# A change to a kernel

A Trainium2 kernel in Tile for eight cores. Each change is traced through the code before it is run; then its result is given, and at the end why.

## The inputs

From the reference program:

~~~python
kernel_name = 'mk_decoder_preln_d1_seqx_r4_de38f0'
~~~

The reference program's inputs, by name, type and shape, before any split over the cores:

~~~text
x: bfloat16 [2, 1024, 256]
ctx_768: bfloat16 [2, 64, 192]
L0_attn_Wq: bfloat16 [256, 256]
L0_attn_Wk: bfloat16 [256, 256]
L0_attn_Wv: bfloat16 [256, 256]
L0_attn_Wo: bfloat16 [256, 256]
L0_attn_W_down_kv: bfloat16 [256, 64]
L0_attn_W_up_k: bfloat16 [64, 256]
L0_attn_W_up_v: bfloat16 [64, 256]
L0_xattn_q_w: bfloat16 [256, 256]
L0_xattn_q_b: bfloat16 [256]
L0_xattn_kv_w: bfloat16 [192, 512]
L0_xattn_kv_b: bfloat16 [512]
L0_xattn_proj_w: bfloat16 [256, 256]
L0_xattn_proj_b: bfloat16 [256]
L0_ffn_Wr: bfloat16 [256, 16]
L0_ffn_Wg: bfloat16 [16, 256, 128]
L0_ffn_Wu: bfloat16 [16, 256, 128]
L0_ffn_Wd: bfloat16 [16, 128, 256]
L0_ffn_Sg: bfloat16 [256, 256]
L0_ffn_Su: bfloat16 [256, 256]
L0_ffn_Sd: bfloat16 [256, 256]
~~~

## The kernel

This version passes the check below.

~~~python
import ml_dtypes
import numpy as np
import concourse.bass as bass
from concourse import mybir
from concourse.libnrt import PhysicalAddress, get_dma_mask_from_physical, logical_to_physical_core_id
ACT = mybir.ActivationFunctionType
ALU = mybir.AluOpType
AX = mybir.AxisListType
F32 = mybir.dt.float32
BF = mybir.dt.bfloat16
F16 = mybir.dt.float16
U32 = mybir.dt.uint32
RATE = 0.01 * 0.01
SHIFT = 30.0
EPS = 1e-5
def input_shard_spec():
    return {"x": ("core_a", None, None), "ctx_768": ("core_a", None, None)}
def _tables():
    j = np.arange(1024, dtype=np.float64)
    f = np.zeros((4, 128, 1160), np.float64)
    for r in range(4):
        up = (j + 256 * r < 1024).astype(np.float64)
        up[:256] = 1.0
        plus = up * np.exp(-RATE * j)
        minus = (1 - up) * np.exp(RATE * (j - 1024))
        cols = np.r_[0:256, 392:1160]
        f[r, :64, cols] = plus[:, None]
        f[r, 64:, cols] = minus[:, None]
        f[r, 64:, 256:384] = np.exp(RATE * j[:128])
        f[r, :, 384:392] = (1.0 / (plus + minus)).reshape(8, 128).T
    i = np.arange(256, dtype=np.float64)
    sg = np.exp(RATE * np.stack([i, -i])) / 16.0
    g = np.repeat(sg, 64, axis=0)
    k = np.arange(128)
    small = np.zeros((128, 154))
    small[:, 0:128] = np.minimum(1.0, np.exp(2 * RATE * (k[:, None] - k[None, :])))
    small[k, 128 + k // 16] = 1
    small[k, 136 + k // 64] = 1
    small[:, 138:154] = np.arange(16)
    sel = np.zeros((128, 8, 2, 64))
    for h in range(16):
        sel[h, h // 2, h % 2, :] = -1
    f32 = lambda a, *s: np.ascontiguousarray(a.reshape(*s), dtype=np.float32)
    return (
        f32(f, 512, 1160),
        f32(g, 128, 256),
        f32(small, 128, 154),
        np.ascontiguousarray(sel.reshape(128, 1024)).astype(ml_dtypes.bfloat16),
        np.eye(128, dtype=np.float16),
        np.eye(128).astype(ml_dtypes.bfloat16),
    )
def kernel(tc, ins, outs):
    nc = tc.nc
    out = outs[0]
    V, S, G, T, SP = nc.vector, nc.scalar, nc.gpsimd, nc.tensor, nc.sync
    ftab, gtab, stab, selt, idt, idbt = [
        nc.inline_tensor(a, name=f"tab{n}") for n, a in enumerate(_tables())
    ]
    from contextlib import ExitStack
    with ExitStack() as es:
        cp = es.enter_context(tc.tile_pool(name="const", bufs=1))
        wp = es.enter_context(tc.tile_pool(name="work", bufs=2))
        pp_ = es.enter_context(tc.tile_pool(name="probs", bufs=4))
        ps_s = es.enter_context(tc.tile_pool(name="ps_s", bufs=2, space=bass.MemoryType.PSUM))
        ps_o = es.enter_context(tc.tile_pool(name="ps_o", bufs=1, space=bass.MemoryType.PSUM))
        ps_m = es.enter_context(tc.tile_pool(name="ps_m", bufs=2, space=bass.MemoryType.PSUM))
        def ctile(shape, dt, name):
            return cp.tile(shape, dt, name=name, tag=name)
        def mps(shape, dt=F32):
            return ps_m.tile(shape, dt, name="mps", tag="mps")
        x = ins["x"]
        pid = SP.partition_id()
        r4 = SP.snap(pid % 4)
        xr = [ctile([128, 2, 256], BF, f"xr{p}") for p in range(4)]
        def load_x(p):
            SP.dma_start(
                out=xr[p][:],
                in_=x[0, bass.ds(((r4 + p) % 4) * 256, 256), :].rearrange("(t p) d -> p t d", p=128),
            )
        def load(eng, shape, src, name, dt=BF):
            t = ctile(shape, dt, name)
            eng.dma_start(out=t[:], in_=src)
            return t
        wupk = ctile([128, 256], BF, "wupk")
        wupv = ctile([128, 256], BF, "wupv")
        fac = ctile([128, 1160], F32, "fac")
        load_x(0)
        ident = load(S, [128, 128], idt[:, :], "ident", F16)
        S.dma_start(out=wupk[0:64, :], in_=ins["L0_attn_W_up_k"][:, :])
        wq = load(S, [128, 2, 256], ins["L0_attn_Wq"].rearrange("(p j) n -> p j n", j=2), "wq")
        wk = load(S, [128, 2, 256], ins["L0_attn_Wk"].rearrange("(p j) n -> p j n", j=2), "wk")
        wv = load(S, [128, 2, 256], ins["L0_attn_Wv"].rearrange("(p j) n -> p j n", j=2), "wv")
        wd_ = load(S, [128, 2, 64], ins["L0_attn_W_down_kv"].rearrange("(m p) c -> p m c", p=128), "wdn")
        small = load(SP, [128, 154], stab[:, :], "small", F32)
        mt, mk, mv_, iota = small[:, 0:128], small[:, 128:136], small[:, 136:138], small[:, 138:154]
        gt = load(SP, [128, 256], gtab[:, :], "gt", F32)
        SP.dma_start(out=fac[:, 0:392], in_=ftab[bass.ds(r4 * 128, 128), 0:392])
        SP.dma_start(out=wupv[0:64, :], in_=ins["L0_attn_W_up_v"][:, :])
        SP.dma_start(out=wupv[64:128, :], in_=ins["L0_attn_W_up_v"][:, :])
        for p in range(1, 4):
            load_x(p)
        SP.dma_start(out=fac[:, 392:1160], in_=ftab[bass.ds(r4 * 128, 128), 392:1160])
        identb = load(SP, [128, 128], idbt[:, :], "identb", BF)
        ctx = load(SP, [64, 192], ins["ctx_768"][0], "ctx")
        kvw = ctile([128, 2, 512], BF, "kvw")
        SP.dma_start(out=kvw[:, 0, :], in_=ins["L0_xattn_kv_w"][0:128, :])
        SP.dma_start(out=kvw[0:64, 1, :], in_=ins["L0_xattn_kv_w"][128:192, :])
        brow = ctile([128, 4, 256], BF, "brow")
        wo = load(SP, [128, 2, 256], ins["L0_attn_Wo"].rearrange("(c p) n -> p c n", p=128), "wo")
        qw = load(SP, [128, 2, 256], ins["L0_xattn_q_w"].rearrange("(p j) n -> p j n", j=2), "qw")
        pw = load(SP, [128, 2, 256], ins["L0_xattn_proj_w"].rearrange("(c p) n -> p c n", p=128), "pw")
        sel = load(SP, [128, 8, 128], selt.rearrange("p (a b) -> p a b", a=8), "sel", BF)
        wr = load(SP, [128, 2, 16], ins["L0_ffn_Wr"].rearrange("(p j) e -> p j e", j=2), "wr")
        sgw = load(SP, [128, 2, 256], ins["L0_ffn_Sg"].rearrange("(p j) n -> p j n", j=2), "sgw")
        suw = load(SP, [128, 2, 256], ins["L0_ffn_Su"].rearrange("(p j) n -> p j n", j=2), "suw")
        sdw = load(SP, [128, 2, 256], ins["L0_ffn_Sd"].rearrange("(c p) n -> p c n", p=128), "sdw")
        wg, wu, wd = [], [], []
        for q in range(4):
            es4 = slice(4 * q, 4 * q + 4)
            wg.append(load(SP, [128, 4, 2, 128], ins["L0_ffn_Wg"][es4].rearrange("e (p j) n -> p e j n", j=2), f"wg{q}"))
            wu.append(load(SP, [128, 4, 2, 128], ins["L0_ffn_Wu"][es4].rearrange("e (p j) n -> p e j n", j=2), f"wu{q}"))
            wd.append(load(SP, [128, 4, 256], ins["L0_ffn_Wd"][es4].rearrange("e f n -> f e n"), f"wd{q}"))
        mhalf = ctile([128, 2], F32, "mhalf")
        V.memset(mhalf[:], -0.5)
        warm = ctile([128, 2], F32, "warm")
        V.memset(warm[:], 1.0)
        G.tensor_tensor(out=warm[:], in0=warm[:], in1=mhalf[:], op=ALU.pow)
        V.memset(wupk[64:128, :], 0.0)
        vaug = ctile([128, 8, 16, 17], F16, "vaug")
        V.memset(vaug[:, :, :, 16:17], 1.0)
        zer = ctile([128, 272], F16, "zer")
        V.memset(zer[:], 0.0)
        upT = mps([128, 2, 64])
        for c in range(2):
            T.matmul(upT[:, c, :], wupk[:, c * 128 : (c + 1) * 128], ident[:, 0:64])
        bd = ctile([128, 2, 8, 64], F16, "bd")
        for c in range(2):
            V.tensor_tensor(out=bd[:, c], in0=upT[:, c, :].unsqueeze(1).to_broadcast([128, 8, 64]), in1=mk.unsqueeze(2).to_broadcast([128, 8, 64]), op=ALU.mult)
        wqT = ctile([128, 2, 2, 128], F16, "wqT")
        tp = mps([128, 2, 2, 128])
        for c in range(2):
            for j in range(2):
                T.matmul(tp[:, c, j, :], wq[:, j, c * 128 : (c + 1) * 128], ident[:])
        S.copy(out=wqT[:], in_=tp[:])
        wkvT = ctile([128, 2, 2, 128], F16, "wkvT")
        tp = mps([128, 2, 2, 128])
        for m in range(2):
            for j in range(2):
                T.matmul(tp[:, m, j, :], wk[:, j, m * 128 : (m + 1) * 128], ident[:], start=True, stop=False)
                T.matmul(tp[:, m, j, :], wv[:, j, m * 128 : (m + 1) * 128], ident[:], start=False, stop=True)
        S.copy(out=wkvT[:], in_=tp[:])
        mq = ctile([128, 2, 2, 8, 2, 64], F16, "mq")
        for c in range(2):
            mp = ps_s.tile([128, 2, 512], F32, name="s", tag="s")
            for j in range(2):
                T.matmul(mp[:, j, :], wqT[:, c, j, :], bd[:, c].rearrange("p h c -> p (h c)"))
            for j in range(2):
                (V.tensor_copy if j else S.copy)(out=mq[:, j, c, :, 0, :], in_=mp[:, j, :].rearrange("p (h c) -> p h c", c=64))
                V.tensor_copy(out=mq[:, j, c, :, 1, :], in_=mq[:, j, c, :, 0, :])
        wkd = ctile([128, 2, 2, 64], F16, "wkd")
        wps = mps([128, 2, 64])
        for j in range(2):
            for m in range(2):
                T.matmul(wps[:, j, :], wkvT[:, m, j, :], wd_[:, m, :], start=(m == 0), stop=(m == 1))
        S.copy(out=wkd[:], in_=wps[:].unsqueeze(2).to_broadcast([128, 2, 2, 64]))
        def layernorm_T(src, n, eng, tag):
            st = wp.tile([128, n, 6], F32, name="st", tag="st" + tag)
            mv = wp.tile([128, n, 2], F32, name="mvv", tag="mvv" + tag)
            for i in range(n):
                V.bn_stats(out=st[:, i, :], in_=src[i])
            for i in range(n):
                V.bn_aggr(out=mv[:, i, :], in_=st[:, i, :])
            ve = wp.tile([128, n], F32, name="ve", tag="ve" + tag)
            V.tensor_scalar(out=ve[:], in0=mv[:, :, 1], scalar1=EPS, scalar2=None, op0=ALU.add)
            rs = wp.tile([128, n], F32, name="rs", tag="rs" + tag)
            G.tensor_tensor(out=rs[:], in0=ve[:], in1=mhalf[:, 0:n], op=ALU.pow)
            xh = wp.tile([128, n, 256], F16, name="xh", tag="xh" + tag)
            for i in range(n):
                V.tensor_scalar(out=xh[:, i, :], in0=src[i], scalar1=mv[:, i, 0:1], scalar2=rs[:, i : i + 1], op0=ALU.subtract, op1=ALU.mult)
            tp = mps([128, 2, n * 128], F16)
            for i in range(n):
                for j in range(2):
                    T.transpose(tp[:, j, i * 128 : (i + 1) * 128], xh[:, i, :].rearrange("p (d j) -> p j d", j=2)[:, j, :], ident[:])
            return tp
        xT = [ctile([128, 2, 256], F16, f"xT{p}") for p in range(4)]
        lat = [ctile([128, 256], F16, f"lat{p}") for p in range(4)]
        latb = ctile([128, 128], F16, "latb")
        qa = [ctile([128, 16, 128], F16, f"qa{t}") for t in range(2)]
        def make_q(t):
            for g in range(4):
                qp = mps([128, 4, 128])
                for hh in range(4):
                    h = 4 * g + hh
                    for j in range(2):
                        T.matmul(qp[:, hh, :], mq[:, j, h // 8, h % 8].rearrange("p a c -> p (a c)"), xT[0][:, j, t * 128 : (t + 1) * 128], start=(j == 0), stop=(j == 1))
                V.tensor_tensor(out=qa[t][:, 4 * g : 4 * g + 4, :], in0=qp[:], in1=gt[:, t * 128 : (t + 1) * 128].unsqueeze(1).to_broadcast([128, 4, 128]), op=ALU.mult)
        def make_kv(p):
            tp = layernorm_T([xr[p][:, 0, :], xr[p][:, 1, :]], 2, V, "a")
            if p == 0:
                S.copy(out=xT[p][:, 0, :], in_=tp[:, 0, :])
                V.tensor_copy(out=xT[p][:, 1, :], in_=tp[:, 1, :])
            else:
                V.tensor_copy(out=xT[p][:], in_=tp[:])
            lp = mps([128, 256])
            for j in range(2):
                T.matmul(lp[:], wkd[:, j].rearrange("p a c -> p (a c)"), xT[p][:, j, :], start=(j == 0), stop=(j == 1))
            c0 = 0 if p == 0 else 392 + (p - 1) * 256
            V.tensor_tensor(out=lat[p][:], in0=lp[:], in1=fac[:, c0 : c0 + 256], op=ALU.mult)
            if p == 0:
                make_q(0)
                V.tensor_tensor(out=latb[:], in0=lp[:, 0:128], in1=fac[:, 256:384], op=ALU.mult)
            vp = mps([128, 2, 256])
            for t in range(2):
                T.matmul(vp[:, t, :], lat[p][:, t * 128 : (t + 1) * 128], wupv[:])
            for t in range(2):
                kt = 2 * p + t
                V.tensor_scalar(out=vaug[:, kt, :, 0:16], in0=vp[:, t, :].rearrange("p (h d) -> p h d", d=16), scalar1=fac[:, 384 + kt : 385 + kt], scalar2=None, op0=ALU.mult)
        o_ps = {}
        def open_o(t):
            o = ps_o.tile([128, 16, 17], F32, name=f"o{t}", tag=f"o{t}")
            T.matmul(o[:].rearrange("p h d -> p (h d)"), zer[:, 0:128], zer[:], start=True, stop=False, skip_group_check=True)
            o_ps[t] = o
        def attn(t, kt, last):
            for half in range(2):
                s = ps_s.tile([128, 2, 512], F32, name="s", tag="s")
                for gi in range(2):
                    g = 2 * half + gi
                    lhs = latb[:] if (t == 1 and kt == 0) else lat[kt // 2][:, (kt % 2) * 128 : (kt % 2) * 128 + 128]
                    T.matmul(s[:, gi, :], lhs, qa[t][:, 4 * g : 4 * g + 4, :].rearrange("p h q -> p (h q)"))
                src = s[:].rearrange("p a n -> p (a n)")
                if kt == t:
                    sd = wp.tile([128, 1024], F32, name="sd", tag="sd")
                    V.tensor_tensor(out=sd[:].rearrange("p (h q) -> p h q", q=128), in0=s[:].rearrange("p a (h q) -> p (a h) q", q=128), in1=mt.unsqueeze(1).to_broadcast([128, 8, 128]), op=ALU.mult)
                    src = sd[:]
                pr = pp_.tile([128, 8, 128], BF, name="pr", tag="pr")
                S.activation(out=pr[:].rearrange("p h q -> p (h q)"), in_=src, func=ACT.Exp, bias=-SHIFT)
                for hh in range(8):
                    h = half * 8 + hh
                    T.matmul(o_ps[t][:, h, :], pr[:, hh, :], vaug[:, kt, h, :], start=False, stop=last, skip_group_check=True)
        def normalise(o, t, name):
            rl = wp.tile([128, 16], F32, name="rl", tag="rl")
            V.reciprocal(out=rl[:], in_=o[:, :, 16])
            on = wp.tile([128, 256], F16, name="on", tag="on")
            V.tensor_tensor(out=on[:].rearrange("p (h d) -> p h d", d=16), in0=o[:, :, 0:16], in1=rl[:].unsqueeze(2).to_broadcast([128, 16, 16]), op=ALU.mult)
            tp = mps([128, 2, 128], F16)
            for c in range(2):
                T.transpose(tp[:, c, :], on[:, c * 128 : (c + 1) * 128], ident[:])
            oT = wp.tile([128, 2, 128], F16, name="oT", tag="oT")
            V.tensor_copy(out=oT[:], in_=tp[:])
            return oT
        kbd = ctile([128, 2, 512], F16, "kbd")
        vbd = ctile([128, 8, 34], F16, "vbd")
        brow_ld = [(0, ins["L0_xattn_q_b"][:].unsqueeze(0)), (1, ins["L0_xattn_kv_b"][0:256].unsqueeze(0)), (2, ins["L0_xattn_kv_b"][256:512].unsqueeze(0)), (3, ins["L0_xattn_proj_b"][:].unsqueeze(0))]
        mpad = [ctile([128, 128], BF, f"mpad{t}") for t in range(2)]
        ones = ctile([128, 128], F16, "ones")
        cT = ctile([128, 2, 2, 64], BF, "cT")
        def more_consts():
            G.memset(kvw[64:128, 1, :], 0.0)
            G.memset(brow[:], 0.0)
            for i, src in brow_ld:
                SP.dma_start(out=brow[0:1, i, :], in_=src)
            G.memset(ones[:], 1.0)
            G.memset(cT[:], 0.0)
            for t in range(2):
                G.memset(mpad[t][:], 0.0)
        def cross_prep():
            ctp = mps([128, 2, 64], BF)
            T.transpose(ctp[:, 0, :], ctx[:, 0:128], identb[0:64, 0:64])
            T.transpose(ctp[0:64, 1, :], ctx[:, 128:192], identb[0:64, 0:64])
            V.tensor_copy(out=cT[:, 0, :, :], in_=ctp[:, 0, :].unsqueeze(1).to_broadcast([128, 2, 64]))
            V.tensor_copy(out=cT[0:64, 1, :, :], in_=ctp[0:64, 1, :].unsqueeze(1).to_broadcast([64, 2, 64]))
            for gg in range(2):
                kp = mps([128, 64])
                for c in range(2):
                    T.matmul(kp[:], kvw[:, c, gg * 128 : (gg + 1) * 128], cT[:, c, 0, :], start=(c == 0), stop=False)
                T.matmul(kp[:], brow[:, 1, gg * 128 : (gg + 1) * 128], ones[:, 0:64], start=False, stop=True)
                V.tensor_tensor(out=kbd[:, gg].rearrange("p (h k) -> p h k", k=64), in0=kp[:].unsqueeze(1).to_broadcast([128, 8, 64]), in1=mk.unsqueeze(2).to_broadcast([128, 8, 64]), op=ALU.mult)
            vp = mps([128, 256])
            for c in range(2):
                T.matmul(vp[:], cT[:, c].rearrange("p a k -> p (a k)"), kvw[:, c, 256:512], start=(c == 0), stop=False)
            T.matmul(vp[:], ones[:], brow[:, 2, :], start=False, stop=True)
            v5 = vbd[:].rearrange("p a (b d) -> p a b d", d=17)
            for b in range(2):
                V.tensor_scalar(out=v5[:, :, b, 0:16], in0=vp[:].rearrange("p (a b d) -> p a b d", b=2, d=16)[:, :, b, :], scalar1=mv_[:, b : b + 1], scalar2=None, op0=ALU.mult)
                V.tensor_copy(out=v5[:, :, b, 16:17], in_=mv_[:, b : b + 1].unsqueeze(1).to_broadcast([128, 8, 1]))
        x2 = [ctile([128, 256], F32, f"x2_{t}") for t in range(2)]
        xT3 = [ctile([128, 2, 128], F16, f"xT3_{t}") for t in range(2)]
        cw = [ctile([128, 16], F16, f"cw{t}") for t in range(2)]
        def chain(t):
            oT = normalise(o_ps[t], t, "a")
            ap = mps([128, 256])
            for c in range(2):
                T.matmul(ap[:], oT[:, c, :], wo[:, c, :], start=(c == 0), stop=(c == 1))
            x1 = wp.tile([128, 256], F32, name="x1", tag="x1")
            V.tensor_tensor(out=x1[:], in0=ap[:], in1=xr[0][:, t, :], op=ALU.add)
            tp = layernorm_T([x1[:]], 1, V, "b")
            x2T = wp.tile([128, 2, 128], F16, name="x2T", tag="x2T")
            V.tensor_copy(out=x2T[:], in_=tp[:])
            qp = mps([128, 2, 128])
            for gg in range(2):
                for j in range(2):
                    T.matmul(qp[:, gg, :], qw[:, j, gg * 128 : (gg + 1) * 128], x2T[:, j, :], start=(j == 0), stop=False)
                T.matmul(qp[:, gg, :], brow[:, 0, gg * 128 : (gg + 1) * 128], ones[:], start=False, stop=True)
            q2 = wp.tile([128, 2, 128], F16, name="q2", tag="q2")
            V.tensor_scalar(out=q2[:], in0=qp[:], scalar1=0.25, scalar2=None, op0=ALU.mult)
            for gg in range(2):
                sn = mps([128, 8, 64])
                T.matmul(sn[:].rearrange("p h k -> p (h k)"), q2[:, gg, :], kbd[:, gg, :])
                V.tensor_reduce(out=mpad[t][:, gg * 8 : gg * 8 + 8], in_=sn[:], axis=AX.X, op=ALU.max)
            mtp = mps([128, 128], BF)
            T.transpose(mtp[:], mpad[t][:], identb[:])
            mT = wp.tile([128, 128], BF, name="mT", tag="mT")
            V.tensor_copy(out=mT[:], in_=mtp[:])
            p2 = wp.tile([128, 8, 128], BF, name="p2", tag="p2")
            for gg in range(2):
                st = mps([128, 4, 128])
                for a in range(4):
                    T.matmul(st[:, a, :], kbd[:, gg, a * 128 : (a + 1) * 128], q2[:, gg, :], start=True, stop=False)
                    T.matmul(st[:, a, :], sel[:, gg * 4 + a, :], mT[:], start=False, stop=True)
                S.activation(out=p2[:, gg * 4 : gg * 4 + 4, :], in_=st[:], func=ACT.Exp)
            o2 = mps([128, 16, 17])
            for a in range(8):
                T.matmul(o2[:, 2 * a : 2 * a + 2, :].rearrange("p h d -> p (h d)"), p2[:, a, :], vbd[:, a, :])
            oT2 = normalise(o2, t, "b")
            pp = mps([128, 256])
            for c in range(2):
                T.matmul(pp[:], oT2[:, c, :], pw[:, c, :], start=(c == 0), stop=False)
            T.matmul(pp[:], ones[:], brow[:, 3, :], start=False, stop=True)
            V.tensor_tensor(out=x2[t][:], in0=pp[:], in1=x1[:], op=ALU.add)
            tp = layernorm_T([x2[t][:]], 1, V, "c")
            V.tensor_copy(out=xT3[t][:], in_=tp[:])
            rp = mps([128, 16])
            for j in range(2):
                T.matmul(rp[:], xT3[t][:, j, :], wr[:, j, :], start=(j == 0), stop=(j == 1))
            lg = wp.tile([128, 16], F32, name="lg", tag="lg")
            V.tensor_copy(out=lg[:], in_=rp[:])
            m8 = wp.tile([128, 8], F32, name="m8", tag="m8")
            V.max(out=m8[:], in_=lg[:])
            i8 = wp.tile([128, 8], U32, name="i8", tag="i8")
            V.max_index(out=i8[:], in_max=m8[:], in_values=lg[:])
            i8f = wp.tile([128, 2], F32, name="i8f", tag="i8f")
            V.tensor_copy(out=i8f[:], in_=i8[:, 0:2])
            nm = wp.tile([128, 1], F32, name="nm", tag="nm")
            V.tensor_scalar(out=nm[:], in0=m8[:, 0:1], scalar1=-1.0, scalar2=None, op0=ALU.mult)
            ex = wp.tile([128, 16], F32, name="ex", tag="ex")
            sm = wp.tile([128, 1], F32, name="sm", tag="sm")
            S.activation(out=ex[:], in_=lg[:], func=ACT.Exp, bias=nm[:], accum_out=sm[:])
            rsm = wp.tile([128, 1], F32, name="rsm", tag="rsm")
            V.reciprocal(out=rsm[:], in_=sm[:])
            s0 = wp.tile([128, 16], F32, name="s0", tag="s0")
            V.tensor_scalar(out=s0[:], in0=iota, scalar1=i8f[:, 0:1], scalar2=None, op0=ALU.is_equal)
            s1 = wp.tile([128, 16], F32, name="s1", tag="s1")
            V.scalar_tensor_tensor(out=s1[:], in0=iota, scalar=i8f[:, 1:2], in1=s0[:], op0=ALU.is_equal, op1=ALU.add)
            V.scalar_tensor_tensor(out=cw[t][:], in0=ex[:], scalar=rsm[:], in1=s1[:], op0=ALU.mult, op1=ALU.mult)
        ot = [ctile([128, 256], BF, f"ot{t}") for t in range(2)]
        cbs = [ctile([128, 16, 128], F16, f"cbs{t}") for t in range(2)]
        def cbcast(t):
            for grp in range(4):
                cb = mps([128, 4, 128])
                for e in range(4):
                    T.matmul(cb[:, e, :], cw[t][:, grp * 4 + e : grp * 4 + e + 1].to_broadcast([128, 128]), ident[:])
                (S.copy if t and grp % 2 else V.tensor_copy)(out=cbs[t][:, 4 * grp : 4 * grp + 4, :], in_=cb[:])
        def ffn(t):
            y = ps_o.tile([128, 256], F32, name=f"y{t}", tag=f"o{t}")
            nu = 0
            per = 4 if t else 2
            groups = [None] + [list(range(b, b + per)) for b in range(0, 16, per)]
            for grp in groups:
                n = 2 if grp is None else per
                if t:
                    gu = ps_s.tile([128, 2, 4, 128], F32, name="s", tag="s")[:, :, 0:n, :]
                else:
                    gu = mps([128, 2, n, 128])
                gp, up = gu[:, 0], gu[:, 1]
                for dst, wa, sa in ((gp, wg, sgw), (up, wu, suw)):
                    for e in range(n):
                        for j in range(2):
                            lhs = sa[:, j, e * 128 : (e + 1) * 128] if grp is None else wa[grp[e] // 4][:, grp[e] % 4, j, :]
                            T.matmul(dst[:, e, :], lhs, xT3[t][:, j, :], start=(j == 0), stop=(j == 1))
                th = wp.tile([128, n, 128], F16, name="th", tag="th")
                S.activation(out=th[:], in_=gp, func=ACT.Tanh, scale=0.5)
                h1 = wp.tile([128, n, 128], BF, name="h1", tag="h1")
                V.scalar_tensor_tensor(out=h1[:], in0=th[:], scalar=1.0, in1=gp, op0=ALU.add, op1=ALU.mult)
                us = wp.tile([128, n, 128], BF, name="us", tag="us")
                if grp is None or t:
                    S.activation(out=us[:], in_=up, func=ACT.Copy, scale=0.5)
                    if grp is not None:
                        uc = wp.tile([128, n, 128], BF, name="uc", tag="uc")
                        V.tensor_tensor(out=uc[:], in0=us[:], in1=cbs[t][:, grp[0] : grp[0] + n, :], op=ALU.mult)
                        us = uc
                else:
                    V.scalar_tensor_tensor(out=us[:], in0=up, scalar=0.5, in1=cbs[t][:, grp[0] : grp[0] + n, :], op0=ALU.mult, op1=ALU.mult)
                h2 = wp.tile([128, n, 128], BF, name="h2", tag="h2")
                (V if t else G).tensor_tensor(out=h2[:], in0=h1[:], in1=us[:], op=ALU.mult)
                for e in range(n):
                    rhs = sdw[:, e, :] if grp is None else wd[grp[e] // 4][:, grp[e] % 4, :]
                    T.matmul(y[:], h2[:, e, :], rhs, start=(nu == 0), stop=(nu == 17))
                    nu += 1
            V.tensor_tensor(out=ot[t][:], in0=y[:], in1=x2[t][:], op=ALU.add)
        every = [ctile([128, 8, 256], BF, f"every{t}") for t in range(2)]
        ov = out.rearrange("b (r t p) d -> p t (b r) d", t=2, p=128)
        def send(cc, t):
            recv = cc.sems[t]
            for arm in tc.SwitchCoreId([mybir.EngineType.Pool, mybir.EngineType.SP], n=512):
                me = arm.logical % 8
                if me == 0:
                    cc.wait_entry_barrier(synchronizes=[every[t][:]])
                    inc = 0
                    for r in range(1, 8):
                        ph = logical_to_physical_core_id(arm.logical + r, arm.node_id_4, trn_type="TRN2")
                        inc += bin(get_dma_mask_from_physical(ph, int(arm) % 128)).count("1")
                    SP.dma_start(out=ov[:, t, 0, :], in_=ot[t][:])
                    cc.wait_inc(recv, inc, acquire=[every[t][:]])
                    SP.dma_start(out=ov[:, t, 1:8, :], in_=every[t][:, 1:8, :])
                else:
                    ph = logical_to_physical_core_id(arm.logical - me, arm.node_id_4, trn_type="TRN2")
                    pa = PhysicalAddress.from_phys(ph, node_id=arm.node_id_4)
                    cc.remote_dma(
                        every[t][:, me, :], ot[t][:], remote_sem=recv, pid=pa.pnc, routing_id=pa.rid,
                        dma_engine_mask=get_dma_mask_from_physical(int(arm) % 128, ph),
                    )
        with tc.collective(replica_groups=[list(range(8))], shared_outs=[e[:] for e in every], sems=2) as cc:
            make_kv(0)
            open_o(0)
            for kt in (1, 0):
                attn(0, kt, False)
            more_consts()
            for p in range(1, 4):
                make_kv(p)
                for kt in (2 * p, 2 * p + 1):
                    attn(0, kt, kt == 7)
            make_q(1)
            cross_prep()
            chain(0)
            cbcast(0)
            ffn(0)
            open_o(1)
            for kt in range(8):
                attn(1, kt, kt == 7)
            chain(1)
            cbcast(1)
            ffn(1)
            send(cc, 0)
            send(cc, 1)
~~~

## The check

Each version is built for the chip and then run in the instruction-level simulator with its race detector on. The run must end, and the outputs must be finite and agree with the reference within bounds. A version can fail by a data race, a semaphore race, a deadlock, NaN or inf, wrong values, a read of memory that it has not written, or a refusal by the build. The simulator fills memory that was never written with NaN and refuses most reads of bytes that still belong to an earlier tile. Tile gives a tile its slot at its first write; tiles of one tag take their slots in the order in which the code first writes them, while other ready work may be reordered; a deadlock over slots is found when the kernel is built.

## Change 1, to the kernel above

~~~diff
--- before.py
+++ after.py
@@ -120,123 +120,161 @@
             wg.append(load(SP, [128, 4, 2, 128], ins["L0_ffn_Wg"][es4].rearrange("e (p j) n -> p e j n", j=2), f"wg{q}"))
             wu.append(load(SP, [128, 4, 2, 128], ins["L0_ffn_Wu"][es4].rearrange("e (p j) n -> p e j n", j=2), f"wu{q}"))
             wd.append(load(SP, [128, 4, 256], ins["L0_ffn_Wd"][es4].rearrange("e f n -> f e n"), f"wd{q}"))
+        PEN = mybir.EngineType
         mhalf = ctile([128, 2], F32, "mhalf")
         V.memset(mhalf[:], -0.5)
         warm = ctile([128, 2], F32, "warm")
         V.memset(warm[:], 1.0)
         G.tensor_tensor(out=warm[:], in0=warm[:], in1=mhalf[:], op=ALU.pow)
+        wact = ctile([128, 2], F32, "wact")
+        S.activation(out=wact[:], in_=mhalf[:], func=ACT.Exp)
         V.memset(wupk[64:128, :], 0.0)
+        zer = ctile([128, 512], F16, "zer")
+        V.memset(zer[:], 0.0)
         vaug = ctile([128, 8, 16, 17], F16, "vaug")
         V.memset(vaug[:, :, :, 16:17], 1.0)
-        zer = ctile([128, 272], F16, "zer")
-        V.memset(zer[:], 0.0)
-        upT = mps([128, 2, 64])
-        for c in range(2):
-            T.matmul(upT[:, c, :], wupk[:, c * 128 : (c + 1) * 128], ident[:, 0:64])
-        bd = ctile([128, 2, 8, 64], F16, "bd")
-        for c in range(2):
-            V.tensor_tensor(out=bd[:, c], in0=upT[:, c, :].unsqueeze(1).to_broadcast([128, 8, 64]), in1=mk.unsqueeze(2).to_broadcast([128, 8, 64]), op=ALU.mult)
-        wqT = ctile([128, 2, 2, 128], F16, "wqT")
-        tp = mps([128, 2, 2, 128])
-        for c in range(2):
+        def ln_stats(src, name):
+            st = wp.tile([128, 6], F32, name="st" + name, tag="st" + name)
+            mv = wp.tile([128, 2], F32, name="mvv" + name, tag="mvv" + name)
+            ve = wp.tile([128, 1], F32, name="ve" + name, tag="ve" + name)
+            rs = wp.tile([128, 1], F32, name="rs" + name, tag="rs" + name)
+            V.bn_stats(out=st[:], in_=src)
+            V.bn_aggr(out=mv[:], in_=st[:])
+            V.tensor_scalar(out=ve[:], in0=mv[:, 1:2], scalar1=EPS, scalar2=None, op0=ALU.add)
+            G.tensor_tensor(out=rs[:], in0=ve[:], in1=mhalf[:, 0:1], op=ALU.pow)
+            return mv, rs
+        def ln_apply(eng, src, mv, rs, name):
+            xh = wp.tile([128, 256], F16, name="xh" + name, tag="xh" + name)
+            eng.tensor_scalar(out=xh[:], in0=src, scalar1=mv[:, 0:1], scalar2=rs[:], op0=ALU.subtract, op1=ALU.mult)
+            return xh
+        def ln_T(tp, xh):
             for j in range(2):
-                T.matmul(tp[:, c, j, :], wq[:, j, c * 128 : (c + 1) * 128], ident[:])
-        S.copy(out=wqT[:], in_=tp[:])
-        wkvT = ctile([128, 2, 2, 128], F16, "wkvT")
-        tp = mps([128, 2, 2, 128])
-        for m in range(2):
-            for j in range(2):
-                T.matmul(tp[:, m, j, :], wk[:, j, m * 128 : (m + 1) * 128], ident[:], start=True, stop=False)
-                T.matmul(tp[:, m, j, :], wv[:, j, m * 128 : (m + 1) * 128], ident[:], start=False, stop=True)
-        S.copy(out=wkvT[:], in_=tp[:])
-        mq = ctile([128, 2, 2, 8, 2, 64], F16, "mq")
-        for c in range(2):
-            mp = ps_s.tile([128, 2, 512], F32, name="s", tag="s")
-            for j in range(2):
-                T.matmul(mp[:, j, :], wqT[:, c, j, :], bd[:, c].rearrange("p h c -> p (h c)"))
-            for j in range(2):
-                (V.tensor_copy if j else S.copy)(out=mq[:, j, c, :, 0, :], in_=mp[:, j, :].rearrange("p (h c) -> p h c", c=64))
-                V.tensor_copy(out=mq[:, j, c, :, 1, :], in_=mq[:, j, c, :, 0, :])
-        wkd = ctile([128, 2, 2, 64], F16, "wkd")
-        wps = mps([128, 2, 64])
-        for j in range(2):
-            for m in range(2):
-                T.matmul(wps[:, j, :], wkvT[:, m, j, :], wd_[:, m, :], start=(m == 0), stop=(m == 1))
-        S.copy(out=wkd[:], in_=wps[:].unsqueeze(2).to_broadcast([128, 2, 2, 64]))
-        def layernorm_T(src, n, eng, tag):
-            st = wp.tile([128, n, 6], F32, name="st", tag="st" + tag)
-            mv = wp.tile([128, n, 2], F32, name="mvv", tag="mvv" + tag)
-            for i in range(n):
-                V.bn_stats(out=st[:, i, :], in_=src[i])
-            for i in range(n):
-                V.bn_aggr(out=mv[:, i, :], in_=st[:, i, :])
-            ve = wp.tile([128, n], F32, name="ve", tag="ve" + tag)
-            V.tensor_scalar(out=ve[:], in0=mv[:, :, 1], scalar1=EPS, scalar2=None, op0=ALU.add)
-            rs = wp.tile([128, n], F32, name="rs", tag="rs" + tag)
-            G.tensor_tensor(out=rs[:], in0=ve[:], in1=mhalf[:, 0:n], op=ALU.pow)
-            xh = wp.tile([128, n, 256], F16, name="xh", tag="xh" + tag)
-            for i in range(n):
-                V.tensor_scalar(out=xh[:, i, :], in0=src[i], scalar1=mv[:, i, 0:1], scalar2=rs[:, i : i + 1], op0=ALU.subtract, op1=ALU.mult)
-            tp = mps([128, 2, n * 128], F16)
-            for i in range(n):
-                for j in range(2):
-                    T.transpose(tp[:, j, i * 128 : (i + 1) * 128], xh[:, i, :].rearrange("p (d j) -> p j d", j=2)[:, j, :], ident[:])
+                T.transpose(tp[:, j, :], xh[:].rearrange("p (d j) -> p j d", j=2)[:, j, :], ident[:])
+        def layernorm_T(src):
+            mv, rs = ln_stats(src, "c")
+            xh = ln_apply(V, src, mv, rs, "c")
+            tp = mps([128, 2, 128], F16)
+            ln_T(tp, xh)
             return tp
         xT = [ctile([128, 2, 256], F16, f"xT{p}") for p in range(4)]
         lat = [ctile([128, 256], F16, f"lat{p}") for p in range(4)]
         latb = ctile([128, 128], F16, "latb")
+        qT = [ctile([128, 2, 128], F16, f"qT{t}") for t in range(2)]
         qa = [ctile([128, 16, 128], F16, f"qa{t}") for t in range(2)]
-        def make_q(t):
-            for g in range(4):
-                qp = mps([128, 4, 128])
-                for hh in range(4):
-                    h = 4 * g + hh
-                    for j in range(2):
-                        T.matmul(qp[:, hh, :], mq[:, j, h // 8, h % 8].rearrange("p a c -> p (a c)"), xT[0][:, j, t * 128 : (t + 1) * 128], start=(j == 0), stop=(j == 1))
-                V.tensor_tensor(out=qa[t][:, 4 * g : 4 * g + 4, :], in0=qp[:], in1=gt[:, t * 128 : (t + 1) * 128].unsqueeze(1).to_broadcast([128, 4, 128]), op=ALU.mult)
-        def make_kv(p):
-            tp = layernorm_T([xr[p][:, 0, :], xr[p][:, 1, :]], 2, V, "a")
-            if p == 0:
-                S.copy(out=xT[p][:, 0, :], in_=tp[:, 0, :])
-                V.tensor_copy(out=xT[p][:, 1, :], in_=tp[:, 1, :])
-            else:
-                V.tensor_copy(out=xT[p][:], in_=tp[:])
-            lp = mps([128, 256])
+        bd = ctile([128, 2, 8, 2, 64], F16, "bd")
+        wkvT = ctile([128, 2, 2, 128], F16, "wkvT")
+        wkd = ctile([128, 2, 2, 64], F16, "wkd")
+        def q_proj(t):
+            qp = mps([128, 2, 128])
+            for c in range(2):
+                for j in range(2):
+                    T.matmul(qp[:, c, :], wq[:, j, c * 128 : (c + 1) * 128], xT[0][:, j, t * 128 : (t + 1) * 128], start=(j == 0), stop=(j == 1))
+            (V.tensor_copy if t else S.copy)(out=qT[t][:], in_=qp[:])
+        def q_absorb(t, g, pool=None):
+            qp = mps([128, 4, 128])
+            c = g // 2
+            for hh in range(4):
+                T.matmul(qp[:, hh, :], bd[:, c, 4 * (g % 2) + hh].rearrange("p a c -> p (a c)"), qT[t][:, c, :])
+            V.tensor_tensor(out=qa[t][:, 4 * g : 4 * g + 4, :], in0=qp[:], in1=gt[:, t * 128 : (t + 1) * 128].unsqueeze(1).to_broadcast([128, 4, 128]), op=ALU.mult)
+        def fcol(p):
+            return 0 if p == 0 else 392 + (p - 1) * 256
+        def lat_mm(p, cols, dup=False):
+            lo, hi = cols
+            lp = mps([128, hi - lo])
             for j in range(2):
-                T.matmul(lp[:], wkd[:, j].rearrange("p a c -> p (a c)"), xT[p][:, j, :], start=(j == 0), stop=(j == 1))
-            c0 = 0 if p == 0 else 392 + (p - 1) * 256
-            V.tensor_tensor(out=lat[p][:], in0=lp[:], in1=fac[:, c0 : c0 + 256], op=ALU.mult)
-            if p == 0:
-                make_q(0)
-                V.tensor_tensor(out=latb[:], in0=lp[:, 0:128], in1=fac[:, 256:384], op=ALU.mult)
+                T.matmul(lp[:], wkd[:, j].rearrange("p a c -> p (a c)"), xT[p][:, j, lo:hi], start=(j == 0), stop=(j == 1))
+            V.tensor_tensor(out=lat[p][:, lo:hi], in0=lp[:], in1=fac[:, fcol(p) + lo : fcol(p) + hi], op=ALU.mult)
+            if dup:
+                V.tensor_tensor(out=latb[:], in0=lp[:], in1=fac[:, 256:384], op=ALU.mult)
+        def v_up(p):
             vp = mps([128, 2, 256])
             for t in range(2):
                 T.matmul(vp[:, t, :], lat[p][:, t * 128 : (t + 1) * 128], wupv[:])
             for t in range(2):
                 kt = 2 * p + t
                 V.tensor_scalar(out=vaug[:, kt, :, 0:16], in0=vp[:, t, :].rearrange("p (h d) -> p h d", d=16), scalar1=fac[:, 384 + kt : 385 + kt], scalar2=None, op0=ALU.mult)
+        def prologue():
+            wtile = ps_s.tile([128, 2, 512], F32, name="s", tag="s")
+            for i in range(6):
+                T.matmul(wtile[:, i % 2, :], zer[:, 0:128], zer[:])
+            upT = mps([128, 2, 64])
+            for c in range(2):
+                T.matmul(upT[:, c, :], wupk[:, c * 128 : (c + 1) * 128], ident[:, 0:64])
+            def mkbd(c):
+                V.tensor_tensor(out=bd[:, c, :, 0, :], in0=upT[:, c, :].unsqueeze(1).to_broadcast([128, 8, 64]), in1=mk.unsqueeze(2).to_broadcast([128, 8, 64]), op=ALU.mult)
+                V.tensor_copy(out=bd[:, c, :, 1, :], in_=bd[:, c, :, 0, :])
+            mkbd(0)
+            tp = ps_s.tile([128, 2, 512], F32, name="s", tag="s")[:, 0].rearrange("p (m j d) -> p m j d", m=2, j=2)
+            for m in range(2):
+                for j in range(2):
+                    T.matmul(tp[:, m, j, :], wk[:, j, m * 128 : (m + 1) * 128], ident[:], start=True, stop=False)
+                    T.matmul(tp[:, m, j, :], wv[:, j, m * 128 : (m + 1) * 128], ident[:], start=False, stop=True)
+            S.copy(out=wkvT[:], in_=tp)
+            mv0, rs0 = ln_stats(xr[0][:, 0, :], "a0")
+            mv1, rs1 = ln_stats(xr[0][:, 1, :], "a1")
+            mkbd(1)
+            xh0 = ln_apply(V, xr[0][:, 0, :], mv0, rs0, "a0")
+            tp0 = mps([128, 2, 128], F16)
+            ln_T(tp0, xh0)
+            S.copy(out=xT[0][:, :, 0:128], in_=tp0[:])
+            wps = ps_s.tile([128, 2, 512], F32, name="s", tag="s")[:, 0, 0:128].rearrange("p (j c) -> p j c", j=2)
+            for j in range(2):
+                for m in range(2):
+                    T.matmul(wps[:, j, :], wkvT[:, m, j, :], wd_[:, m, :], start=(m == 0), stop=(m == 1))
+            S.copy(out=wkd[:], in_=wps.unsqueeze(2).to_broadcast([128, 2, 2, 64]))
+            xh1 = ln_apply(V, xr[0][:, 1, :], mv1, rs1, "a1")
+            q_proj(0)
+            tp1 = mps([128, 2, 128], F16)
+            ln_T(tp1, xh1)
+            V.tensor_copy(out=xT[0][:, :, 128:256], in_=tp1[:])
+            lat_mm(0, (128, 256))
+            s1 = ln_stats(xr[1][:, 0, :], "b0")
+            s2 = ln_stats(xr[1][:, 1, :], "b1")
+            q_absorb(0, 0)
+            q_absorb(0, 1)
+            xh2 = ln_apply(G, xr[1][:, 0, :], *s1, "b0")
+            xh3 = ln_apply(G, xr[1][:, 1, :], *s2, "b1")
+            q_absorb(0, 2)
+            q_absorb(0, 3)
+            lat_mm(0, (0, 128), dup=True)
+            return xh2, xh3
+        def kv_rest(p, xhs, eng):
+            tp = mps([128, 2, 256], F16)
+            for i in range(2):
+                ln_T(tp[:, :, i * 128 : (i + 1) * 128], xhs[i])
+            eng(out=xT[p][:], in_=tp[:])
+            lat_mm(p, (0, 256))
+            v_up(p)
+        def make_kv(p):
+            st = [ln_stats(xr[p][:, i, :], f"b{i}") for i in range(2)]
+            xhs = [ln_apply(G, xr[p][:, i, :], *st[i], f"b{i}") for i in range(2)]
+            kv_rest(p, xhs, V.tensor_copy)
         o_ps = {}
         def open_o(t):
             o = ps_o.tile([128, 16, 17], F32, name=f"o{t}", tag=f"o{t}")
-            T.matmul(o[:].rearrange("p h d -> p (h d)"), zer[:, 0:128], zer[:], start=True, stop=False, skip_group_check=True)
+            T.matmul(o[:].rearrange("p h d -> p (h d)"), zer[:, 0:128], zer[:, 0:272], start=True, stop=False, skip_group_check=True)
             o_ps[t] = o
+        def attn_p(t, kt, half):
+            s = ps_s.tile([128, 2, 512], F32, name="s", tag="s")
+            for gi in range(2):
+                g = 2 * half + gi
+                lhs = latb[:] if (t == 1 and kt == 0) else lat[kt // 2][:, (kt % 2) * 128 : (kt % 2) * 128 + 128]
+                T.matmul(s[:, gi, :], lhs, qa[t][:, 4 * g : 4 * g + 4, :].rearrange("p h q -> p (h q)"))
+            src = s[:].rearrange("p a n -> p (a n)")
+            if kt == t:
+                sd = wp.tile([128, 1024], F32, name="sd", tag="sd")
+                V.tensor_tensor(out=sd[:].rearrange("p (h q) -> p h q", q=128), in0=s[:].rearrange("p a (h q) -> p (a h) q", q=128), in1=mt.unsqueeze(1).to_broadcast([128, 8, 128]), op=ALU.mult)
+                src = sd[:]
+            pr = pp_.tile([128, 8, 128], BF, name="pr", tag="pr")
+            S.activation(out=pr[:].rearrange("p h q -> p (h q)"), in_=src, func=ACT.Exp, bias=-SHIFT)
+            return pr
+        def attn_o(t, kt, half, pr, last):
+            for hh in range(8):
+                h = half * 8 + hh
+                T.matmul(o_ps[t][:, h, :], pr[:, hh, :], vaug[:, kt, h, :], start=False, stop=last, skip_group_check=True)
         def attn(t, kt, last):
             for half in range(2):
-                s = ps_s.tile([128, 2, 512], F32, name="s", tag="s")
-                for gi in range(2):
-                    g = 2 * half + gi
-                    lhs = latb[:] if (t == 1 and kt == 0) else lat[kt // 2][:, (kt % 2) * 128 : (kt % 2) * 128 + 128]
-                    T.matmul(s[:, gi, :], lhs, qa[t][:, 4 * g : 4 * g + 4, :].rearrange("p h q -> p (h q)"))
-                src = s[:].rearrange("p a n -> p (a n)")
-                if kt == t:
-                    sd = wp.tile([128, 1024], F32, name="sd", tag="sd")
-                    V.tensor_tensor(out=sd[:].rearrange("p (h q) -> p h q", q=128), in0=s[:].rearrange("p a (h q) -> p (a h) q", q=128), in1=mt.unsqueeze(1).to_broadcast([128, 8, 128]), op=ALU.mult)
-                    src = sd[:]
-                pr = pp_.tile([128, 8, 128], BF, name="pr", tag="pr")
-                S.activation(out=pr[:].rearrange("p h q -> p (h q)"), in_=src, func=ACT.Exp, bias=-SHIFT)
-                for hh in range(8):
-                    h = half * 8 + hh
-                    T.matmul(o_ps[t][:, h, :], pr[:, hh, :], vaug[:, kt, h, :], start=False, stop=last, skip_group_check=True)
+                attn_o(t, kt, half, attn_p(t, kt, half), last)
         def normalise(o, t, name):
             rl = wp.tile([128, 16], F32, name="rl", tag="rl")
             V.reciprocal(out=rl[:], in_=o[:, :, 16])
@@ -293,7 +331,7 @@
                 T.matmul(ap[:], oT[:, c, :], wo[:, c, :], start=(c == 0), stop=(c == 1))
             x1 = wp.tile([128, 256], F32, name="x1", tag="x1")
             V.tensor_tensor(out=x1[:], in0=ap[:], in1=xr[0][:, t, :], op=ALU.add)
-            tp = layernorm_T([x1[:]], 1, V, "b")
+            tp = layernorm_T(x1[:])
             x2T = wp.tile([128, 2, 128], F16, name="x2T", tag="x2T")
             V.tensor_copy(out=x2T[:], in_=tp[:])
             qp = mps([128, 2, 128])
@@ -327,7 +365,7 @@
                 T.matmul(pp[:], oT2[:, c, :], pw[:, c, :], start=(c == 0), stop=False)
             T.matmul(pp[:], ones[:], brow[:, 3, :], start=False, stop=True)
             V.tensor_tensor(out=x2[t][:], in0=pp[:], in1=x1[:], op=ALU.add)
-            tp = layernorm_T([x2[t][:]], 1, V, "c")
+            tp = layernorm_T(x2[t][:])
             V.tensor_copy(out=xT3[t][:], in_=tp[:])
             rp = mps([128, 16])
             for j in range(2):
@@ -359,18 +397,15 @@
                 cb = mps([128, 4, 128])
                 for e in range(4):
                     T.matmul(cb[:, e, :], cw[t][:, grp * 4 + e : grp * 4 + e + 1].to_broadcast([128, 128]), ident[:])
-                (S.copy if t and grp % 2 else V.tensor_copy)(out=cbs[t][:, 4 * grp : 4 * grp + 4, :], in_=cb[:])
+                (S.copy if t == 0 or grp % 2 else V.tensor_copy)(out=cbs[t][:, 4 * grp : 4 * grp + 4, :], in_=cb[:])
         def ffn(t):
             y = ps_o.tile([128, 256], F32, name=f"y{t}", tag=f"o{t}")
             nu = 0
-            per = 4 if t else 2
+            per = 4
             groups = [None] + [list(range(b, b + per)) for b in range(0, 16, per)]
             for grp in groups:
                 n = 2 if grp is None else per
-                if t:
-                    gu = ps_s.tile([128, 2, 4, 128], F32, name="s", tag="s")[:, :, 0:n, :]
-                else:
-                    gu = mps([128, 2, n, 128])
+                gu = ps_s.tile([128, 2, 4, 128], F32, name="s", tag="s")[:, :, 0:n, :]
                 gp, up = gu[:, 0], gu[:, 1]
                 for dst, wa, sa in ((gp, wg, sgw), (up, wu, suw)):
                     for e in range(n):
@@ -382,14 +417,12 @@
                 h1 = wp.tile([128, n, 128], BF, name="h1", tag="h1")
                 V.scalar_tensor_tensor(out=h1[:], in0=th[:], scalar=1.0, in1=gp, op0=ALU.add, op1=ALU.mult)
                 us = wp.tile([128, n, 128], BF, name="us", tag="us")
-                if grp is None or t:
+                if True:
                     S.activation(out=us[:], in_=up, func=ACT.Copy, scale=0.5)
                     if grp is not None:
                         uc = wp.tile([128, n, 128], BF, name="uc", tag="uc")
-                        V.tensor_tensor(out=uc[:], in0=us[:], in1=cbs[t][:, grp[0] : grp[0] + n, :], op=ALU.mult)
+                        (V if t else G).tensor_tensor(out=uc[:], in0=us[:], in1=cbs[t][:, grp[0] : grp[0] + n, :], op=ALU.mult)
                         us = uc
-                else:
-                    V.scalar_tensor_tensor(out=us[:], in0=up, scalar=0.5, in1=cbs[t][:, grp[0] : grp[0] + n, :], op0=ALU.mult, op1=ALU.mult)
                 h2 = wp.tile([128, n, 128], BF, name="h2", tag="h2")
                 (V if t else G).tensor_tensor(out=h2[:], in0=h1[:], in1=us[:], op=ALU.mult)
                 for e in range(n):
@@ -400,6 +433,7 @@
         every = [ctile([128, 8, 256], BF, f"every{t}") for t in range(2)]
         ov = out.rearrange("b (r t p) d -> p t (b r) d", t=2, p=128)
         def send(cc, t):
+            S.dma_start(out=ov[:, t, 0, :], in_=ot[t][:])
             recv = cc.sems[t]
             for arm in tc.SwitchCoreId([mybir.EngineType.Pool, mybir.EngineType.SP], n=512):
                 me = arm.logical % 8
@@ -409,7 +443,6 @@
                     for r in range(1, 8):
                         ph = logical_to_physical_core_id(arm.logical + r, arm.node_id_4, trn_type="TRN2")
                         inc += bin(get_dma_mask_from_physical(ph, int(arm) % 128)).count("1")
-                    SP.dma_start(out=ov[:, t, 0, :], in_=ot[t][:])
                     cc.wait_inc(recv, inc, acquire=[every[t][:]])
                     SP.dma_start(out=ov[:, t, 1:8, :], in_=every[t][:, 1:8, :])
                 else:
@@ -420,25 +453,34 @@
                         dma_engine_mask=get_dma_mask_from_physical(int(arm) % 128, ph),
                     )
         with tc.collective(replica_groups=[list(range(8))], shared_outs=[e[:] for e in every], sems=2) as cc:
-            make_kv(0)
-            open_o(0)
-            for kt in (1, 0):
+            with tc.manual_schedule(engines={PEN.DVE, PEN.Activation, PEN.PE, PEN.Pool}):
+                xhs = prologue()
+                open_o(0)
+                prs = [attn_p(0, 1, half) for half in range(2)]
+                v_up(0)
+                for half in range(2):
+                    attn_o(0, 1, half, prs[half], False)
+                kv_rest(1, xhs, V.tensor_copy)
+            for kt in (2, 3, 0):
                 attn(0, kt, False)
             more_consts()
-            for p in range(1, 4):
+            for p in range(2, 4):
                 make_kv(p)
                 for kt in (2 * p, 2 * p + 1):
                     attn(0, kt, kt == 7)
-            make_q(1)
+                if p == 2:
+                    q_proj(1)
+                    for g in range(4):
+                        q_absorb(1, g)
             cross_prep()
             chain(0)
             cbcast(0)
-            ffn(0)
             open_o(1)
             for kt in range(8):
                 attn(1, kt, kt == 7)
             chain(1)
             cbcast(1)
+            ffn(0)
             ffn(1)
             send(cc, 0)
             send(cc, 1)
~~~

### Trace

1. Hunks in order.
   - Constants: adds `PEN`, `wact` (SBUF, Exp of `mhalf`), and widens `zer` to [128, 512].
   - Weights: drops `wqT` and `mq`; `bd` becomes [128, 2, 8, 2, 64]; adds `qT`; Q is projected first and absorbed afterwards.
   - Layernorm: splits into `ln_stats`, `ln_apply`, `ln_T`, with tags per name; `xh` for p ≥ 1 is computed by G.
   - `prologue`, `kv_rest`, `attn_p`, `attn_o`: new order over tags `s`, `mps`, `pr`.
   - `layernorm_T` in `chain`: one tag suffix "c" for both calls.
   - `cbcast`, `ffn`: t=0 now uses S copies, groups of four, tag `s`, and a G multiply into `uc`.
   - `send`: an unconditional `S.dma_start(out=ov[:, t, 0, :], ...)` replaces the one on core 0.
   - Main order: a `manual_schedule` block, `ffn(0)` moved after `cbcast(1)`.

2. Is the new Q algebra the same? Before, `mq` held Wq·bd for each head and `qa` was mq^T·xT. Now `q_proj` forms, for chunk c, the sum over j of `wq[:, j, c*128:(c+1)*128]`^T · `xT[0][:, j, ...]`, and `q_absorb` multiplies by `bd[:, c, 4 * (g % 2) + hh]`. Head h = 4g+hh has chunk h//8 = g//2 and index h%8 = 4(g%2)+hh. Trips: g=0, hh=0 gives c=0, index 0; g=2, hh=1 gives head 9, c=1, index 1; g=3, hh=3 gives head 15, c=1, index 7. The pair `a c` flattens to 128 columns, and `mkbd` writes slot 0 and copies it to slot 1. The product is associative, so only an fp16 rounding of `qT` is new.

3. Who writes the bytes of the prologue before they are read? `upT` reads `wupk`: rows 0–63 by DMA, 64–127 by `V.memset`. `bd` is filled by `mkbd(0)` and `mkbd(1)`; `q_absorb` follows both. `xT[0][:, :, 0:128]` is written by `S.copy` before `q_proj(0)`; columns 128:256 by `V.tensor_copy` before `lat_mm(0, (128, 256))`. `lat[0]` gets its upper half there and its lower half, with `latb`, from `lat_mm(0, (0, 128), dup=True)`. `attn_p(0, 1, half)` reads columns 128:256 and all four groups of `qa[0]`, all written. `v_up(0)` fills `vaug` for kt 0 and 1 before `attn_o(0, 1, ...)`. No unwritten byte is read.

4. Can program order on four engines stop on a slot? `mps` has two slots of one bank. The sequence is upT, tp0, qp, tp1, lp, absorb 0, absorb 1, absorb 2, absorb 3, lp. For each tile, the release of the one two before it is enough: for qp that is upT, whose last reader is `mkbd(1)`, earlier in the text; for tp1 it is tp0, read by `S.copy` earlier; for lp it is qp, read by `S.copy` into `qT[0]`; for absorb 0 it is tp1, read by `V.tensor_copy`; for each later one it is a tile read by a V multiply already printed. In tag `s`: wtile, tp, wps, then two scores. For wps it is wtile, which has no reader and six finished writers; for score 0 it is tp, read into `wkvT`; for score 1 it is wps, read into `wkd`. Every edge points backwards in the text, so printed order cannot form a cycle. Two `pr` tiles are held out of four.

5. Does holding `xhs` across the block exhaust tags? `xhb0` and `xhb1` have two slots each. The prologue takes one, `make_kv(2)` the second, `make_kv(3)` the first again, released by the transposes of `kv_rest(1)`. `layernorm_T` now puts four uses on "c" per suffix over two chains; in each, statistics and `xhc` are consumed by the transposes before the next call. No holder outlives a later demand.

6. Are the operands legal? G's `ln_apply` reads `xr` in SBUF with fp32 [P, 1] scalars and writes fp16 SBUF. G's `uc` reads `us` and `cbs`, both SBUF. The Trainium skill's PSUM page bars GpSimd from PSUM; `gp` and `up` go only to S and V. The warm-up matmul writes 512 fp32 columns, exactly one bank. The slice `[:, 0].rearrange("p (m j d) ...")` covers 512 = 2·2·128; wps covers 128 = 2·64. bf16 `wq` with fp16 `xT` is a 16-bit pair, and it compares with `qw` against `x2T`, which this code multiplies in `chain`.

7. Is accumulation in PSUM intact? `open_o(0)` writes 272 columns with `start=True`, then every head matmul has `start=False`. The kt order is 1; 2, 3, 0; 4, 5; 6, 7, with `last` at 7: each once. In `q_proj` the second group's `start=True` clears bits of the bank, but the c=0 sum is already complete, and the skill's PSUM page states that only bits, not data, are cleared. `wkvT` likewise closes each pair before the next opens. In `ffn` groups, each column block finishes j=0,1 before the next starts; gate and up halves occupy 4·128 fp32 each, one bank apiece. `nu` runs 2+16 = 18, so stop at 17 is reached for t=0 too.

8. Does moving `ffn(0)` break something? `y0` takes tag `o0`, whose `o_ps[0]` was last read by `normalise` in `chain(0)`. `open_o(1)` takes `o1`, free from the start; `y1` takes it after `chain(1)`. `cbs[0]`, `xT3[0]` and `x2[0]` are constant tiles per t and survive. `qa[1]` is produced at p == 2, after `xT[0]` is whole and before `attn(1, ...)`. Nothing is overwritten early.

9. Does the unconditional output DMA collide? On core 0, S writes row 0 of `ov` and SP writes rows 1:8; the bytes are disjoint, and `ot[t]` is only read. On the other seven cores the DMA fills part of a local `out`, which the earlier version did not write at all, so its content there cannot have been the result. `ot[t]` is then read by two DMAs, which is no conflict. `inc` and `recv` are untouched, and S is not among the engines of the switch.

10. Space: `mq` (8 KiB) and `wqT` leave; `bd` grows by 2 KiB, `qT` adds 1 KiB, and small tags follow. PSUM stays 4+2+2 = 8 banks. SBUF shrinks or holds.

11. Forecast: no fault is found. The riskiest new access is the prologue's reuse of `mps` and `s` in fixed order; `mkbd(1)` standing before `q_proj(0)` closes the tightest link. The semantics of `manual_schedule` are not printed and remain the residual doubt. A pass is expected.

Verdict before the run: it passes the check (chance of passing: 83 in 100).

### Result

The version passed the check.

## Why change 1 passed

A near version read memory that it had not written, or went out of bounds:

~~~text
concourse.bass_interp.WorkerFailure: Worker process crashed during simulation: 1 (exit code 1), 2 (exit code 1), 3 (exit code 1), 4 (exit code 1), 5 (exit code 1), 6 (exit code 1), 7 (exit code 1), 8 (exit code 1)
Worker 1 raised RuntimeError: Attempt to read data for sbuf tensor vaug_202 (id: 48) accessed memory that's partially uninitialized
(The other workers' errors are in this exception's `raised`, and on stderr.)
~~~

From that version to this one:

~~~diff
--- before.py
+++ after.py
@@ -255,21 +255,25 @@
             T.matmul(o[:].rearrange("p h d -> p (h d)"), zer[:, 0:128], zer[:, 0:272], start=True, stop=False, skip_group_check=True)
             o_ps[t] = o
+        def attn_p(t, kt, half):
+            s = ps_s.tile([128, 2, 512], F32, name="s", tag="s")
+            for gi in range(2):
+                g = 2 * half + gi
+                lhs = latb[:] if (t == 1 and kt == 0) else lat[kt // 2][:, (kt % 2) * 128 : (kt % 2) * 128 + 128]
+                T.matmul(s[:, gi, :], lhs, qa[t][:, 4 * g : 4 * g + 4, :].rearrange("p h q -> p (h q)"))
+            src = s[:].rearrange("p a n -> p (a n)")
+            if kt == t:
+                sd = wp.tile([128, 1024], F32, name="sd", tag="sd")
+                V.tensor_tensor(out=sd[:].rearrange("p (h q) -> p h q", q=128), in0=s[:].rearrange("p a (h q) -> p (a h) q", q=128), in1=mt.unsqueeze(1).to_broadcast([128, 8, 128]), op=ALU.mult)
+                src = sd[:]
+            pr = pp_.tile([128, 8, 128], BF, name="pr", tag="pr")
+            S.activation(out=pr[:].rearrange("p h q -> p (h q)"), in_=src, func=ACT.Exp, bias=-SHIFT)
+            return pr
+        def attn_o(t, kt, half, pr, last):
+            for hh in range(8):
+                h = half * 8 + hh
+                T.matmul(o_ps[t][:, h, :], pr[:, hh, :], vaug[:, kt, h, :], start=False, stop=last, skip_group_check=True)
         def attn(t, kt, last):
             for half in range(2):
-                s = ps_s.tile([128, 2, 512], F32, name="s", tag="s")
-                for gi in range(2):
-                    g = 2 * half + gi
-                    lhs = latb[:] if (t == 1 and kt == 0) else lat[kt // 2][:, (kt % 2) * 128 : (kt % 2) * 128 + 128]
-                    T.matmul(s[:, gi, :], lhs, qa[t][:, 4 * g : 4 * g + 4, :].rearrange("p h q -> p (h q)"))
-                src = s[:].rearrange("p a n -> p (a n)")
-                if kt == t:
-                    sd = wp.tile([128, 1024], F32, name="sd", tag="sd")
-                    V.tensor_tensor(out=sd[:].rearrange("p (h q) -> p h q", q=128), in0=s[:].rearrange("p a (h q) -> p (a h) q", q=128), in1=mt.unsqueeze(1).to_broadcast([128, 8, 128]), op=ALU.mult)
-                    src = sd[:]
-                pr = pp_.tile([128, 8, 128], BF, name="pr", tag="pr")
-                S.activation(out=pr[:].rearrange("p h q -> p (h q)"), in_=src, func=ACT.Exp, bias=-SHIFT)
-                for hh in range(8):
-                    h = half * 8 + hh
-                    T.matmul(o_ps[t][:, h, :], pr[:, hh, :], vaug[:, kt, h, :], start=False, stop=last, skip_group_check=True)
+                attn_o(t, kt, half, attn_p(t, kt, half), last)
         def normalise(o, t, name):
             rl = wp.tile([128, 16], F32, name="rl", tag="rl")
@@ -453,7 +457,9 @@
                 xhs = prologue()
                 open_o(0)
-                attn(0, 1, False)
-                kv_rest(1, xhs, S.copy)
+                prs = [attn_p(0, 1, half) for half in range(2)]
                 v_up(0)
+                for half in range(2):
+                    attn_o(0, 1, half, prs[half], False)
+                kv_rest(1, xhs, V.tensor_copy)
             for kt in (2, 3, 0):
                 attn(0, kt, False)
~~~

The easiest place to break was the first attention step inside `tc.manual_schedule(engines={PEN.DVE, PEN.Activation, PEN.PE, PEN.Pool})`. Its value matmuls read `vaug[:, kt, h, :]` for kt = 1, while `V.memset(vaug[:, :, :, 16:17], 1.0)` fills only the seventeenth column. Columns 0:16 come from `v_up(0)` alone, so `v_up(0)` must be written before those matmuls.

The near version called `attn(0, 1, False)`, then `kv_rest(1, xhs, S.copy)`, then `v_up(0)`. Its value matmuls therefore read `vaug` for kt = 1 with column 16 written and columns 0:16 not. The message fits: a read of `vaug_202` that is "partially uninitialized". The message does not name the reading instruction, but only `attn` reads `vaug`, and every other call of it stands after the `v_up` that fills its `kt`, so it is these matmuls.

This version splits `attn` into `attn_p`, which does not read `vaug`, and `attn_o`, which does. The order is both `attn_p`, `v_up(0)`, both `attn_o`. Two `pr` tiles stay alive across `v_up(0)`, and the pool has four. The rule comes from the code and the message: a dependency follows the order in which the code writes the accesses, so a later writer does not feed an earlier reader.

On a chip. No chip run of this version is shown, and a pass in the simulator leaves that open.

The trace in hindsight. The forecast was right. Step 3 decided it: "`v_up(0)` fills `vaug` for kt 0 and 1 before `attn_o(0, 1, ...)`", which is the line separating this version from the failing one. Step 4's slot walk is right as far as it goes, but its `mps` sequence stops at the ten tiles of `prologue`. The scheduled block takes four more, one in `v_up(0)` and three in `kv_rest(1)`, so fourteen over two slots; tag `s` takes five over two. Recounted with those four, each reuse still follows its predecessor's last reader in the text. Step 7's count of 2 + 16 = 18 matmuls into `y` agrees with `stop=(nu == 17)`. Step 11 left open the semantics of `manual_schedule`; the result settles that the printed order builds and runs in the simulator. Step 9 inferred from the earlier version, which passed without writing them, that the outputs of the other seven cores do not matter; the run passed with those partial writes.

To carry over. When an attention step is hoisted ahead of other work, check that every column its matmuls read is written earlier in the text, above all in a tile where a memset fills only one column and a later helper fills the rest.
